# A change to a kernel

A Trainium2 kernel in raw Bass. Each change is traced through the code before it is run; then its result is given, and at the end why.

## The inputs

From the reference program:

~~~python
kernel_name = 'mk_prb_d1_jaxref_r4_e54384'
_drawn_inputs = setup_inputs
def setup_inputs(seed: int=0):
    np.random.seed(seed)
    _w = jnp.asarray
    def _L0_attn_setup():
        import jax, jax.numpy as jnp
        import numpy as np
        NUM_HEADS = 16
        ROPE_BASE = 10000.0
        def _rotate_half(x):
            xr = x.reshape(*x.shape[:-1], -1, 2)
            x1, x2 = (xr[..., 0], xr[..., 1])
            return jnp.stack((-x2, x1), axis=-1).reshape(x.shape)
        def _rope(x):
            hd = x.shape[-1]
            n = x.shape[-2]
            inv_freq = 1.0 / ROPE_BASE ** (jnp.arange(0, hd, 2, dtype=jnp.float32) / hd)
            freqs = jnp.outer(jnp.arange(n, dtype=jnp.float32), inv_freq)
            freqs = jnp.repeat(freqs, 2, axis=-1)
            return x * jnp.cos(freqs) + _rotate_half(x) * jnp.sin(freqs)
        key = jax.random.key(seed)
        k0, k1, k2 = jax.random.split(key, 3)
        B, N, D = (2, 512, 256)
        X = jax.random.normal(k0, (B, N, D), jnp.float32)
        Wqkv = jax.random.normal(k1, (D, 3 * D), jnp.float32) * D ** (-0.5)
        Wout = jax.random.normal(k2, (D, D), jnp.float32) * D ** (-0.5)
        bout = jnp.zeros((D,), jnp.float32)
        return {'X': X, 'Wqkv': Wqkv, 'Wout': Wout, 'bout': bout}
    _L0_attn_in = _L0_attn_setup()
    def _L0_ffn_setup():
        import jax, jax.numpy as jnp
        import numpy as np
        NUM_TRUE = 8
        NUM_NULL = 2
        NUM_EXPERTS = NUM_TRUE + NUM_NULL
        TOP_K = 2
        key = jax.random.key(seed)
        k0, k1, k2 = jax.random.split(key, 3)
        B, S, D = (4, 512, 256)
        inputs = jax.random.normal(k0, (B, S, D), dtype=jnp.float32)
        gate_w = jax.random.normal(k1, (NUM_EXPERTS, D), dtype=jnp.float32) * 0.02
        gate_b = jnp.zeros((NUM_EXPERTS,), dtype=jnp.float32)
        expert_w = jax.random.normal(k2, (NUM_TRUE, D, D), dtype=jnp.float32) * 0.02
        expert_b = jnp.zeros((NUM_TRUE, D), dtype=jnp.float32)
        return {'inputs': inputs, 'gate_w': gate_w, 'gate_b': gate_b, 'expert_w': expert_w, 'expert_b': expert_b}
    _L0_ffn_in = _L0_ffn_setup()
    _d = {'L0_attn_X': _L0_attn_in['X'], 'L0_attn_Wqkv': _L0_attn_in['Wqkv'], 'L0_attn_Wout': _L0_attn_in['Wout'], 'L0_attn_bout': _L0_attn_in['bout'], 'L0_ffn_gate_w': _L0_ffn_in['gate_w'], 'L0_ffn_gate_b': _L0_ffn_in['gate_b'], 'L0_ffn_expert_w': _L0_ffn_in['expert_w'], 'L0_ffn_expert_b': _L0_ffn_in['expert_b']}
    _x0 = _d['L0_attn_X']
    _d['L0_attn_X'] = jax.random.normal(jax.random.fold_in(jax.random.key(seed), 1), (2, 2048, 256), dtype=_x0.dtype)
    del _x0
    return _d
def setup_inputs(seed=0):
    import zlib
    import numpy as np
    out = dict(_drawn_inputs(seed))
    spreads = {'L0_attn_bout': (0.0, 0.1), 'L0_ffn_gate_b': (0.0, 0.1), 'L0_ffn_expert_b': (0.0, 0.1)}
    factors = {}
    for name, (base, spread) in spreads.items():
        noise = np.random.default_rng([zlib.crc32(name.encode()), seed]).standard_normal(out[name].shape)
        drawn = base * np.exp(spread * noise) if base else spread * noise
        out[name] = jnp.asarray(drawn.astype(out[name].dtype))
    for name, factor in factors.items():
        out[name] = (out[name] * factor).astype(out[name].dtype)
    return out
~~~

## The kernel

This version passes the check below. Parts that the changes do not touch are left out, as marked.

~~~python
from contextlib import ExitStack
import numpy as np
import concourse.bass as bass
from concourse import mybir
ALU = mybir.AluOpType
ACT = mybir.ActivationFunctionType
AX = mybir.AxisListType
F32 = mybir.dt.float32
BF16 = mybir.dt.bfloat16
U32 = mybir.dt.uint32
P = 128
B, N, D = 2, 2048, 256
HEADS, HD = 16, 16
EXPERTS, GATES = 8, 10
EPS = 1e-5
SCALE = HD ** -0.5
KC = D // P
TT = N // P
TILES = B * TT
CH = 512
CT = CH // P
CHUNKS = N // CH
QKT = 2 * D // P
HG = 4
# ... lines 25 to 27 left out
BLOCKS = ((3, 0), (2, 1), (1, 2))
PR = sum(n for n, _ in BLOCKS) * HD
MR = 3
LOW = -3.0e38
ONE = 1
def project(nc, x, wqk, wvg, we, be, bout, gb, cos, sin, qk_s, v_s, acc):
    with ExitStack() as ctx:
        sb = lambda n, s, d=F32: ctx.enter_context(nc.sbuf_tensor(n, s, d))
        sems = []
        def sem(n):
            sems.append(ctx.enter_context(nc.semaphore(n)))
            return sems[-1]
        pair = lambda n: [sem(f"{n}{i}") for i in range(2)]
# ... lines 41 to 76 left out
        psT = ctx.enter_context(nc.psum_tensor("psT", [P, 2, CH], F32))
        psQ = ctx.enter_context(nc.psum_tensor("psQ", [P, 2, CH], F32))
        psM = ctx.enter_context(nc.psum_tensor("psM", [P, 2, CH], F32))
        psC = ctx.enter_context(nc.psum_tensor("psC", [P, CH], F32))
# ... lines 81 to 86 left out
        const = sem("const")
# ... lines 88 to 115 left out
        carrier = sem("carrier")
# ... lines 117 to 122 left out
        def _(sp):
# ... lines 124 to 174 left out
        def _(pool):
# ... lines 176 to 212 left out
        def _(act):
# ... lines 214 to 248 left out
        def _(dve):
# ... lines 250 to 257 left out
            def norm_b(base):
                for t in range(CT):
                    dve.wait_ge(dve_step, ONE + base + t + 1)
                    dve.sem_inc(carrier, 1)
                    ins = nc.vector.bn_aggr(mv[:, t, :], stat[:, t, :])
                ins.then_inc(stats, 1)
            def norm_c(s, b, base, before=None):
# ... lines 265 to 269 left out
                for t in range(CT):
                    ins = nc.vector.tensor_scalar(xn[b][:, t, :], xs[b][:, t, :], mv[:, t, 0:1], rstd[:, t:t + 1],
# ... lines 272 to 291 left out
            def gates_b(s, b, base):
# ... lines 293 to 324 left out
                dve.wait_ge(dve_step, ONE + base + 20)
# ... lines 326 to 328 left out
            def combine(s, b, t, base):
                dve.wait_ge(gate_c, ONE + s + 1)
                for n4 in range(EXPERTS // 2):
                    slot, uses = n4 % 2, (EXPERTS // 4) * (CT * s + t)
                    dve.wait_ge(moe_ps, ONE + (EXPERTS // 2) * (CT * s + t) + n4 + 1)
                    e = 2 * n4
                    if n4 > 0:
                        dve.wait_ge(dve_step, ONE + base + n4)
# ... lines 337 to 339 left out
                    if n4 == 0:
                        ins = nc.vector.tensor_scalar(odd[t % 2][:, :], psM[:, slot, D:2 * D],
                                                      c9[b][:, t, e + 1:e + 2], None, ALU.mult)
                    else:
                        dve.wait_ge(moe_read[1 - slot], ONE + uses + (n4 - 1) // 2 + 1)
                        ins = nc.vector.scalar_tensor_tensor(out=odd[t % 2][:, :], in0=psM[:, slot, D:2 * D],
                                                             scalar=c9[b][:, t, e + 1:e + 2], in1=odd[t % 2][:, :],
                                                             op0=ALU.mult, op1=ALU.add)
                    ins.then_inc(moe_read[slot], 1)
                dve.wait_ge(bias_ps, ONE + CT * s + t + 1)
                dve.wait_ge(moe_read[1], ONE + uses + EXPERTS // 4)
                nc.vector.tensor_tensor(odd[t % 2][:, :], psB[:, :], odd[t % 2][:, :], ALU.add
                                        ).then_inc(bias_read, 1)
                dve.wait_ge(dve_step, ONE + base + EXPERTS // 2)
                dve.wait_ge(bias_read, ONE + CT * s + t + 1)
                nc.vector.tensor_tensor(xs[b][:, t, :], xs[b][:, t, :], odd[t % 2][:, :], ALU.add).then_inc(acc_ok, 1)
            GA, GB, CB, NA, NCC = 2, 20, EXPERTS // 2, CT, 1
            FIRST = NA + NCC
            EACH = GA + GB + CT * CB + NA + NCC
            dve.wait_ge(const, ONE + 7)
# ... lines 360 to 363 left out
            def body(j, last):
                dve.wait_ge(trig_in, ONE + 32 * j + 32)
                for b in range(NB):
                    s = 2 * j + b
                    at = FIRST + EACH * s
                    more = not (last and b == 1)
# ... lines 370 to 377 left out
                    at = at + GA + GB
                    if more:
                        norm_a(j + b, 1 - b)
                        norm_b(at)
                        at = at + NA
                    combine(s, b, 0, at)
                    at = at + CB
                    if more:
                        norm_c(s + 1, 1 - b, at, before=s)
                        at = at + NCC
                    for t in range(1, CT):
                        combine(s, b, t, at)
                        at = at + CB
            with dve.Fori(0, CHUNKS - 1) as j:
                body(j, False)
            body(CHUNKS - 1, True)
        @block.tensor
        def _(pe):
            def transposes(s, b):
                pe.wait_ge(xn_ok, ONE + s + 1)
                for k in range(KC):
                    for t in range(CT):
                        ins = pe.transpose(psT[:, k, t * P:(t + 1) * P], xn[b][:, t, k * P:(k + 1) * P], ident[:, :])
                    ins.then_inc(xT_ps, 1)
            pe.wait_ge(const, ONE + 7)
            transposes(0, 0)
            pe.wait_ge(w_in, ONE + 48)
            def body(j, last):
                for b in range(NB):
                    s = 2 * j + b
                    pe.wait_ge(xT_ok, ONE + KC * s + KC)
                    for t in range(CT):
                        if t >= 2:
                            pe.wait_ge(vg_ok, ONE + CT * s + t - 1)
                        for k in range(KC):
                            ins = pe.matmul(psT[:, t % 2, 0:D + GATES], xnT[b][:, k, t * P:(t + 1) * P],
                                            wvg_sb[:, k, :], start=(k == 0), stop=(k == KC - 1))
                        ins.then_inc(vg_ps, 1)
                    for q in range(QKT):
                        pe.wait_ge(rope_ok[(q - 2) % QKT], ONE + s + q // 2)
                        for k in range(KC):
                            ins = pe.matmul(psQ[:, q % 2, :], wqk_sb[:, k, q * P:(q + 1) * P], xnT[b][:, k, :],
                                            start=(k == 0), stop=(k == KC - 1))
                        ins.then_inc(qk_ps, 1)
                    if b == 0:
                        pe.wait_ge(w2_in, ONE + 16 * (EXPERTS + 2))
                    for t in range(CT):
                        for n4 in range(EXPERTS // 2):
                            pe.wait_ge(moe_read[n4 % 2], ONE + (EXPERTS // 4) * (CT * s + t) + n4 // 2)
                            for k in range(KC):
                                ins = pe.matmul(psM[:, n4 % 2, :], xnT[b][:, k, t * P:(t + 1) * P],
                                                we_sb[:, k, n4 * 2 * D:(n4 + 1) * 2 * D],
                                                start=(k == 0), stop=(k == KC - 1))
                            ins.then_inc(moe_ps, 1)
                            if t == 0 and n4 == 1:
                                pe.wait_ge(gate_c, ONE + s + 1)
                                pe.wait_ge(cT_ok, ONE + s)
                                for u in range(CT):
                                    ins = pe.transpose(psC[0:EXPERTS + 1, u * P:(u + 1) * P], c9[b][:, u, :],
                                                       ident[:, :])
                                ins.then_inc(cT_ps, 1)
                        if t == 0:
                            pe.wait_ge(cT_ok, ONE + s + 1)
                        pe.wait_ge(bias_read, ONE + CT * s + t)
                        pe.matmul(psB[:, :], c9T[:, t * P:(t + 1) * P], be_sb[:, :], start=True, stop=True
                                  ).then_inc(bias_ps, 1)
                        if t == 1 and not (last and b == 1):
                            transposes(s + 1, 1 - b)
            with pe.Fori(0, CHUNKS - 1) as j:
                body(j, False)
            body(CHUNKS - 1, True)
def attend(nc, qk_s, v_s, on):
    with ExitStack() as ctx:
        sb = lambda n, s, d=F32: ctx.enter_context(nc.sbuf_tensor(n, s, d))
        sems = []
        def sem(n):
            sems.append(ctx.enter_context(nc.semaphore(n)))
            return sems[-1]
        pair = lambda n: [sem(f"{n}{i}") for i in range(2)]
        quarters = lambda n: [[sem(f"{n}{i}{c}") for c in range(CHUNKS)] for i in range(2)]
        Qs = [sb(f"Qs{i}", [PR + MR, CHUNKS, HG, CH], BF16) for i in range(2)]
# ... lines 459 to 466 stand in the diff
        nmp = sb("nmp", [P, P // MQ, MQ], BF16)
# ... lines 468 to 475 stand in the diff
        psO = ctx.enter_context(nc.psum_tensor("psO", [P, CH], F32))
# ... lines 477 to 492 stand in the diff
        units = [(c, kt) for c in reversed(range(CHUNKS)) for kt in range(CT * c + CT)]
        NU = len(units)
        diag = [kt - CT * c if kt >= CT * c else None for c, kt in units]
        q0s = [0 if d is None else d * P for d in diag]
        ends = [u for u, (c, kt) in enumerate(units) if kt == CT * c + CT - 1]
        PER_BANK = [len(range(i, NU * HG, SB)) for i in range(SB)]
# ... lines 499 to 538 stand in the diff
                row = 0
                for n, p in BLOCKS:
                    rows = slice(row, row + n * HD)
                    row += n * HD
                    sp.dma_start(Qs[r][rows, c, :, :].rearrange("r h n -> r (h n)"),
                                 qk_s[0, g, 0:n, :, c, :, :].rearrange("p d h n -> (p d) (h n)")
                                 ).then_inc(kv_in[r][c], 16)
                    src = qk_s[1, g, p, :, c, :, :].rearrange("d h n -> d (h n)")
                    sp.dma_start(Ks[r][rows, c, :, :].rearrange("r h n -> r (h n)"),
# ... lines 548 to 574 stand in the diff
        @block.gpsimd
# ... lines 576 to 587 stand in the diff
                                        pattern=[[-1, P]], channel_multiplier=1).then_inc(const, 1)
            def body(j):
                for r in range(2):
                    g = 2 * j + r
                    for u, (c, kt) in enumerate(units):
                        if diag[u] is not None:
                            for h in range(HG):
                                n = u * HG + h
                                pool.wait_ge(s_read[n % SB], ONE + PER_BANK[n % SB] * g + n // SB + 1)
                            v = probs[u % 2][:, :, q0s[u]:q0s[u] + P]
                            pool.sem_inc(carrier, 1)
                            nc.gpsimd.affine_select(out=v, in_=v, compare_op=ALU.is_ge, fill=0.0, base=0,
                                                    pattern=[[0, HG], [1, P]], channel_multiplier=-1
                                                    ).then_inc(masked, 1)
            with pool.Fori(0, GROUPS // 2) as j:
# ... lines 603 to 616 stand in the diff
                        for h in range(HG):
                            n = u * HG + h
                            act.wait_ge(s_ps, ONE + NU * HG * g + n + 1)
                            nc.scalar.activation(probs[u % 2][:, h, q0:CH], psS[:, n % SB, q0:CH], ACT.Exp,
                                                 scale=SCALE).then_inc(s_read[n % SB], 1)
                        if u - 1 in ends:
                            copy_out(ends.index(u - 1))
                    copy_out(CHUNKS - 1)
            with act.Fori(0, GROUPS // 2) as j:
                body(j)
# ... lines 627 to 637 stand in the diff
                nc.vector.tensor_copy(nmp[:, 0, :], nm[:, :]).then_inc(m_step, 1)
                dve.wait_ge(m_step, ONE + at + 2)
                nc.vector.tensor_tensor(nm[:, :], nm[:, :], nmp[:, 0, :], ALU.subtract).then_inc(m_step, 1)
                dve.wait_ge(m_step, ONE + at + 3)
# ... lines 642 to 732 stand in the diff
                    more = not (last and r == 1)
                    def scores(u, h):
                        n, q0 = u * HG + h, q0s[u]
                        c, kt = units[u]
                        if h == 0 and kt == 0:
                            pe.wait_ge(m_in[r][c], ONE + 16 * (j + 1))
                        pe.wait_ge(s_read[n % SB], ONE + PER_BANK[n % SB] * g + n // SB)
                        pe.matmul(psS[:, n % SB, q0:CH], Ks[r][:, kt // CT, h, kt % CT * P:(kt % CT + 1) * P],
                                  Qs[r][:, c, h, q0:CH], start=True, stop=True).then_inc(s_ps, 1)
                    def pv(u):
                        c, kt = units[u]
                        q0, end = q0s[u], u in ends
                        if diag[u] is None:
                            for h in range(HG):
                                n = u * HG + h
                                pe.wait_ge(s_read[n % SB], ONE + PER_BANK[n % SB] * g + n // SB + 1)
# ... lines 749 to 788 stand in the diff
def output(nc, wout, acc, on, out):
    with ExitStack() as ctx:
        sem = lambda n: ctx.enter_context(nc.semaphore(n))
        wo = ctx.enter_context(nc.sbuf_tensor("wo", [P, KC, D], F32))
        ident = ctx.enter_context(nc.sbuf_tensor("ident_c", [P, P], F32))
        aT = [ctx.enter_context(nc.sbuf_tensor(f"aT{i}", [P, KC, P], F32)) for i in range(2)]
        psT = ctx.enter_context(nc.psum_tensor("psT_c", [P, 4, CH], F32))
        ps = ctx.enter_context(nc.psum_tensor("ps", [P, 4, CH], F32))
        w_in = sem("wo_in")
        eye = sem("eye")
        t_ps = sem("t_ps")
        t_ok = sem("t_ok")
        o_ps = sem("o_ps")
        o_add = sem("o_add")
        o_out = sem("o_out")
        block = ctx.enter_context(nc.Block())
        @block.sync
        def _(sp):
            sp.dma_start(wo[:, :, :], wout.rearrange("(k p) n -> p k n", p=P)).then_inc(w_in, 16)
            for c in range(TILES // CT):
                sp.wait_ge(o_add, CT * (c + 1))
                sp.dma_start(out[c // CHUNKS, c % CHUNKS * CH:(c % CHUNKS + 1) * CH, :]
                             .rearrange("(t p) d -> p t d", p=P), acc[:, c * CT:(c + 1) * CT, :]).then_inc(o_out, 16)
            sp.wait_ge(o_out, 16 * TILES // CT)
        @block.gpsimd
        def _(pool):
            nc.gpsimd.memset(ident[:, :], 0.0).then_inc(eye, 1)
            pool.wait_ge(eye, 1)
            nc.gpsimd.affine_select(out=ident[:, :], in_=ident[:, :], compare_op=ALU.not_equal, fill=1.0, base=0,
                                    pattern=[[-1, P]], channel_multiplier=1).then_inc(eye, 1)
        @block.tensor
        def _(pe):
            def turn(t):
                if t >= 4:
                    pe.wait_ge(t_ok, t - 3)
                for k in range(KC):
                    ins = pe.transpose(psT[:, t % 4, k * P:(k + 1) * P], on[:, t // TT * KC + k, t % TT, :], ident[:, :])
                ins.then_inc(t_ps, 1)
            pe.wait_ge(eye, 2)
            pe.wait_ge(w_in, 16)
            turn(0)
            for t in range(TILES):
                if t + 1 < TILES:
                    turn(t + 1)
# ... lines 833 to 835 left out
                for k in range(KC):
                    ins = pe.matmul(ps[:, t % 4, 0:D], aT[t % 2][:, k, :], wo[:, k, :],
                                    start=(k == 0), stop=(k == KC - 1))
                ins.then_inc(o_ps, 1)
        @block.scalar
        def _(act):
            for t in range(TILES):
# ... lines 843 to 845 left out
                nc.scalar.copy(aT[t % 2][:, :, :].rearrange("p k n -> p (k n)"), psT[:, t % 4, 0:D]).then_inc(t_ok, 1)
        @block.vector
        def _(dve):
            for t in range(TILES):
                dve.wait_ge(o_ps, t + 1)
                nc.vector.tensor_tensor(acc[:, t, :], ps[:, t % 4, 0:D], acc[:, t, :], ALU.add).then_inc(o_add, 1)
def build(nc, x, wqk, wvg, wout, bout, gb, we, be, cos, sin, out):
    qk_s = nc.dram_tensor("qk_scratch", [2, GROUPS, 3, HD, CHUNKS, HG, CH], BF16, kind="Internal").ap()
    v_s = nc.dram_tensor("v_scratch", [GROUPS, P, TT, HG * VW], F32, kind="Internal").ap()
    with nc.sbuf_tensor("acc", [P, TILES, D], F32) as acc:
        project(nc, x, wqk, wvg, we, be, bout, gb, cos, sin, qk_s, v_s, acc)
        with nc.sbuf_tensor("on", [P, B * KC, TT, P], F32) as on:
            attend(nc, qk_s, v_s, on)
            output(nc, wout, acc, on, out)
def rotary_tables():
    inv = (1.0 / np.float32(10000.0) ** (np.arange(0, HD, 2, dtype=np.float32) / np.float32(HD))).astype(np.float32)
    f = np.arange(N, dtype=np.float32)[None, :] * np.tile(np.repeat(inv, 2), P // HD)[:, None]
    sign = np.where(np.arange(P) % 2 == 0, -1.0, 1.0).astype(np.float32)[:, None]
    return np.cos(f).astype(np.float32), (np.sin(f) * sign).astype(np.float32)
def kernel(L0_attn_X, L0_attn_Wqkv, L0_attn_Wout, L0_attn_bout, L0_ffn_gate_w, L0_ffn_gate_b, L0_ffn_expert_w,
# ... lines 866 to 868 left out
    wqkv = np.asarray(L0_attn_Wqkv)
# ... lines 870 to 889 left out
~~~

## The check

Each version is built for the chip and then run in the instruction-level simulator with its race detector on. The run must end, and the outputs must be finite and agree with the reference within bounds. A version can fail by a data race, a semaphore race, a deadlock, NaN or inf, wrong values, a read of memory that it has not written, or a refusal by the build. The simulator fills memory that was never written with NaN and refuses most reads of bytes that still belong to an earlier tile.

## Change 1, to the kernel above

~~~diff
--- before.py
+++ after.py
@@ -459,8 +459,8 @@
         Ks = [sb(f"Ks{i}", [PR + MR, CHUNKS, HG, CH], BF16) for i in range(2)]
         Vs = [sb(f"Vs{i}", [P, TT, HG * VW]) for i in range(2)]
         probs = [sb(f"probs{i}", [P, HG, CH]) for i in range(2)]
-        causal = sb("causal", [P, 2 * CH], BF16)
-        trash = sb("trash", [P, 2, 2 * CH], BF16)
+        causal = sb("causal", [P, P], BF16)
+        ones = sb("ones", [P, CH], BF16)
         MQ = HG * CT
         blk = sb("blk", [P, CHUNKS * MQ, 2])
         nm = sb("nm", [P, MQ])
@@ -468,8 +468,8 @@
         nmT = [sb(f"nmT{i}", [MR * MQ, P], BF16) for i in range(2)]
         identb = sb("identb", [P, P], BF16)
         identf = sb("identf", [P, P])
-        ot = [sb(f"ot{i}", [P, CH]) for i in range(2)]
-        rs = sb("rs", [P, CT, HG])
+        ot = sb("ot", [P, CH])
+        rs = sb("rs", [P, 2, CT, HG])
         SB = 3
         psS = ctx.enter_context(nc.psum_tensor("psS", [P, SB, CH], F32))
         psP = ctx.enter_context(nc.psum_tensor("psP", [P, 2, 2 * CH], F32))
@@ -477,16 +477,16 @@
         kv_in = quarters("kv_in")
         m_in = quarters("m_in")
         const = sem("const_b")
+        blank = ctx.enter_context(nc.semaphore("blank"))
+        one_rows = sem("one_rows")
         s_ps = sem("s_ps")
         s_read = [sem(f"s_read{i}") for i in range(SB)]
         masked = sem("masked")
         pv_ok = pair("pv_ok")
         o_copied = sem("o_copied")
-        oT_ps = pair("oT_ps")
         r_ok = sem("r_ok")
-        o_norm = sem("o_norm")
-        first_ps = pair("first_ps")
-        first_ok = pair("first_ok")
+        item_ps = pair("item_ps")
+        item_ok = pair("item_ok")
         m_step = sem("m_step")
         carrier = sem("carrier_b")
         pool_b = sem("pool_b")
@@ -499,40 +499,141 @@
         PER_SLOT = NU // 2
         DG = sum(d is not None for d in diag)
         LOADS = 2 * len(BLOCKS) + 1
-        items = []
-        pending = None
-        LATER = 4
-        for c in reversed(range(CHUNKS)):
-            chunk = []
-            for h in range(HG):
-                for qt in range(c * CT, c * CT + CT):
-                    keys = (qt + 1) * P
-                    if qt >= 2 * CT:
-                        chunk.append((h, qt, 0, 2 * CH, False))
-                        chunk.append((h, qt, 2 * CH, keys - 2 * CH, True))
+        W = 2 * CH
+        def of_chunk(ahead, c):
+            head, full = [], []
+            for qt in range(c * CT, c * CT + CT):
+                k0 = W if qt * P >= W else 0
+                keys = (qt + 1) * P - k0
+                nh = 4 if keys <= W // 4 else 2 if keys <= W // 2 else 1
+                head += [("q", ahead, qt, h, nh, k0, keys, True) for h in range(0, HG, nh)]
+                if k0:
+                    full += [("q", ahead, qt, h, 1, 0, W, False) for h in range(HG)]
+            return head + full
+        LATER = 3
+        def with_m(chunks, carried):
+            seq = []
+            for ahead, c in chunks:
+                its = of_chunk(ahead, c)
+                if carried is not None:
+                    its.insert(LATER, ("m",) + carried)
+                seq += its
+                carried = (ahead, c)
+            return seq
+        first_items = with_m([(1, 3), (1, 0)], None)
+        NF = len(first_items)
+        def schedule(more):
+            queue = with_m([(0, 2), (0, 1)] + ([(1, 3), (1, 0)] if more else []), (0, 0))
+            if not more:
+                queue.append(("m", 0, 1))
+            LAT = 120
+            inf = float("inf")
+            order = []
+            t, act, dve, pool = 0.0, 0.0, 0.0, 0.0
+            slot_free = [0.0, 0.0]
+            parts_at = {(0, 0): 0.0}
+            m_at = {3: 0.0, 0: 0.0}
+            s_end, read_end, pv_end, mask_end, copied = {}, {}, {}, {}, {}
+            acts = []
+            for u in range(NU):
+                acts += [("e", u, h) for h in range(HG)]
+                if u - 1 in ends:
+                    acts.append(("c", u - 1))
+            acts.append(("c", NU - 1))
+            ns = nv = n_item = 0
+            outs = []
+            last_q = {}
+            for it in queue:
+                if it[0] == "q":
+                    last_q[it[1], it[2] // CT] = it
+            while ns < NU * HG or nv < NU or queue or outs or acts:
+                while acts:
+                    kind, u = acts[0][:2]
+                    if kind == "e":
+                        h = acts[0][2]
+                        if (u, h) not in s_end or (u >= 2 and u - 2 not in pv_end):
+                            break
+                        act = max(act, s_end[u, h] + LAT, pv_end.get(u - 2, 0.0) + LAT) + (CH - q0s[u]) * 0.833 + 60
+                        read_end[u, h] = act
+                        if h == HG - 1:
+                            if diag[u] is not None:
+                                pool = max(pool, act + LAT) + 700
+                                mask_end[u] = pool
+                            else:
+                                mask_end[u] = act
                     else:
-                        chunk.append((h, qt, 0, keys, True))
-            if pending is not None:
-                chunk.insert(LATER, ("m", pending))
-            pending = c
-            items += chunk
-        items.append(("m", 0))
-        last_of = {}
-        for n, it in enumerate(items):
-            if it[0] != "m":
-                last_of[it[1] // CT] = n
-        NI = len(items)
-        assert NI % 2 == 0
-        START = 3
-        cost = np.cumsum([200 if i[0] == "m" else i[3] + 70 for i in items])
-        ucost = np.cumsum([0] * START + [CH - q for q in q0s[START:]])
-        plan = [[] for _ in range(NU)]
-        for n, c in enumerate(cost):
-            plan[int(np.searchsorted(ucost, (c - 1) / cost[-1] * ucost[-1]))].append(n)
-        plan[NU - 1].remove(NI - 1)
+                        if u not in pv_end:
+                            break
+                        act = max(act, pv_end[u] + LAT) + 490
+                        copied[u] = act
+                        outs.append(u)
+                    acts.pop(0)
+                n = n_item
+                slot = n % 2
+                item, item_at = None, inf
+                if outs and (copied[outs[0]] + LAT <= max(t, slot_free[slot]) or not queue):
+                    item, item_at = ("o", 0, units[outs[0]][0]), max(slot_free[slot], copied[outs[0]] + LAT)
+                elif queue:
+                    item = queue[0]
+                    item_at = slot_free[slot]
+                    if item[0] == "m":
+                        item_at = max(item_at, parts_at[item[1:]] + LAT)
+                s_at = pv_at = inf
+                if ns < NU * HG:
+                    u, h = divmod(ns, HG)
+                    s_at = 0.0
+                    if ns >= SB:
+                        s_at = read_end.get(divmod(ns - SB, HG), inf) + LAT
+                    if units[u][1] == 0:
+                        s_at = max(s_at, m_at.get(units[u][0], inf))
+                if nv < NU:
+                    pv_at = mask_end.get(nv, inf) + LAT
+                    if units[nv][1] == 0 and nv:
+                        pv_at = max(pv_at, copied.get(nv - 1, inf) + LAT)
+                at = min(item_at, s_at, pv_at)
+                t = max(t, at)
+                if item_at <= t:
+                    if item[0] == "q":
+                        cols = item[4] * item[6]
+                        cost, work = cols * 0.417 + (60 * item[4] if item[7] else 0) + 20, cols * 1.042 + 70
+                    elif item[0] == "m":
+                        cost, work = 60, 200
+                    else:
+                        cost, work = 480, 900
+                    t += cost
+                    dve = max(dve, t + LAT) + work
+                    slot_free[slot] = dve + LAT
+                    if item[0] == "m":
+                        m_at[item[2] if item[1] == 0 else -1] = dve + 2800
+                    if item[0] == "q" and last_q[item[1], item[2] // CT] is item:
+                        dve += 1000
+                        parts_at[item[1], item[2] // CT] = dve
+                    outs.pop(0) if item[0] == "o" else queue.pop(0)
+                    order.append(item)
+                    n_item += 1
+                elif pv_at <= t:
+                    t += (CH - q0s[nv]) * 1.75 + 30
+                    pv_end[nv] = t
+                    order.append(("pv", nv))
+                    nv += 1
+                else:
+                    t += (CH - q0s[ns // HG]) * 0.417 + 5
+                    s_end[divmod(ns, HG)] = t
+                    order.append(("s",) + divmod(ns, HG))
+                    ns += 1
+            return order
+        orders = {more: schedule(more) for more in (True, False)}
+        is_item = lambda x: x[0] in "qmo"
+        lists = {more: [x for x in orders[more] if is_item(x)] for more in orders}
+        NI = len(lists[True])
+        assert NI % 2 == 0, (NI, NF, orders[True])
+        M_PARTS = {(0, 2): 2, (0, 1): 3, (1, 3): 4, (1, 0): 5}
+        M_TURN = {(0, 0): 1, (0, 2): 2, (0, 1): 3, (1, 3): 4}
+        def slot_of(n):
+            return (NF + n) % 2
+        def uses(g, n):
+            return NI // 2 * g + (NF + n) // 2
         block = ctx.enter_context(nc.Block())
-        def q_rows(r, h, qt):
-            return Qs[r][0:PR, qt // CT, h, qt % CT * P:(qt % CT + 1) * P]
         @block.sync
         def _(sp):
             def load(g, r, c):
@@ -548,27 +649,30 @@
                                  src.unsqueeze(0).to_broadcast([n, HD, HG * CH])).then_inc(kv_in[r][c], 16)
                 sp.dma_start(Vs[r][:, c * CT:(c + 1) * CT, :],
                              v_s[g, :, c * CT:(c + 1) * CT, :]).then_inc(kv_in[r][c], 16)
-            def store_m(g, r, c):
-                n = items.index(("m", c))
-                sp.wait_ge(first_ok[n % 2], ONE + NI // 2 * g + n // 2 + 1)
+            def store_m(slot, count, turn, r, c):
+                sp.wait_ge(item_ok[slot], ONE + count + 1)
                 sp.dma_start(Qs[r][PR:PR + MR, c, :, :].rearrange("r h n -> r (h n)"),
-                             nmT[c % 2][:, :]).then_inc(m_in[r][c], 16)
-            for r in range(2):
-                for c in reversed(range(CHUNKS)):
-                    load(r, r, c)
+                             nmT[turn % 2][:, :]).then_inc(m_in[r][c], 16)
             for c in reversed(range(CHUNKS)):
-                store_m(0, 0, c)
+                load(0, 0, c)
+            n = first_items.index(("m", 1, 3))
+            store_m(n % 2, n // 2, 0, 0, 3)
+            for c in reversed(range(CHUNKS)):
+                load(1, 1, c)
             def body(j, last):
                 for r in range(2):
                     g = 2 * j + r
-                    for n, c in enumerate(reversed(range(CHUNKS))):
-                        if not last:
-                            u = ends[n]
+                    more = not (last and r == 1)
+                    n = 0
+                    for x in orders[more]:
+                        if x[0] == "m":
+                            store_m(slot_of(n), uses(g, n), M_TURN[x[1:]], r ^ x[1], x[2])
+                        elif x[0] == "pv" and x[1] in ends and not last:
+                            u = x[1]
                             sp.wait_ge(pv_ok[u % 2], ONE + PER_SLOT * g + u // 2 + 1)
                             sp.sem_inc(carrier, 1)
-                            load(g + 2, r, c)
-                        if not (last and r == 1):
-                            store_m(g + 1, 1 - r, c)
+                            load(g + 2, r, units[u][0])
+                        n += is_item(x)
             with sp.Fori(0, GROUPS // 2 - 1) as j:
                 body(j, False)
             body(GROUPS // 2 - 1, True)
@@ -576,12 +680,11 @@
         def _(pool):
             for every in sems:
                 pool.sem_inc(every, ONE)
+            nc.gpsimd.memset(causal[:, :], 0.0).then_inc(pool_b, 1)
             nc.gpsimd.memset(identb[:, :], 0.0).then_inc(pool_b, 1)
             nc.gpsimd.memset(identf[:, :], 0.0).then_inc(pool_b, 1)
-            nc.gpsimd.memset(causal[:, :], 0.0).then_inc(pool_b, 1)
             pool.wait_ge(pool_b, ONE + 3)
-            tri = causal[:, 2 * CH - P:2 * CH]
-            nc.gpsimd.affine_select(out=tri, in_=tri, compare_op=ALU.is_ge, fill=LOW, base=0,
+            nc.gpsimd.affine_select(out=causal[:, :], in_=causal[:, :], compare_op=ALU.is_ge, fill=LOW, base=0,
                                     pattern=[[-1, P]], channel_multiplier=1).then_inc(const, 1)
             for eye in (identb, identf):
                 nc.gpsimd.affine_select(out=eye[:, :], in_=eye[:, :], compare_op=ALU.not_equal, fill=1.0, base=0,
@@ -603,14 +706,19 @@
                 body(j)
         @block.scalar
         def _(act):
+            act.wait_ge(blank, 1)
+            for r in range(2):
+                nc.scalar.copy(Ks[r][PR:PR + MR, :, :, :].rearrange("r c h n -> r (c h) n"),
+                               ones[PR:PR + MR, :].unsqueeze(1).to_broadcast([MR, CHUNKS * HG, CH])
+                               ).then_inc(one_rows, 1)
             def body(j):
                 for r in range(2):
                     g = 2 * j + r
                     def copy_out(n):
-                        u, i, use = ends[n], n % 2, 2 * g + n // 2
+                        u = ends[n]
                         act.wait_ge(pv_ok[u % 2], ONE + PER_SLOT * g + u // 2 + 1)
-                        act.wait_ge(oT_ps[i], ONE + use)
-                        nc.scalar.copy(ot[i][:, :], psO[:, :]).then_inc(o_copied, 1)
+                        act.wait_ge(r_ok, ONE + CHUNKS * g + n)
+                        nc.scalar.copy(ot[:, :], psO[:, :]).then_inc(o_copied, 1)
                     for u, (c, kt) in enumerate(units):
                         q0 = q0s[u]
                         act.wait_ge(pv_ok[u % 2], ONE + PER_SLOT * g + u // 2)
@@ -627,11 +735,10 @@
         @block.vector
         def _(dve):
             MS = 5
-            def parts(g, c):
-                at = MS * (CHUNKS * g + CHUNKS - 1 - c)
-                n = last_of[c]
-                for k in (n - 1, n):
-                    dve.wait_ge(first_ok[k % 2], ONE + NI // 2 * g + k // 2 + 1)
+            def parts(turn, c, waits):
+                at = MS * turn
+                for slot, count in waits:
+                    dve.wait_ge(item_ok[slot], ONE + count + 1)
                 nc.vector.tensor_reduce(nm[:, :], blk[:, c * MQ:(c + 1) * MQ, :], AX.X, ALU.max, negate=True
                                         ).then_inc(m_step, 1)
                 dve.wait_ge(m_step, ONE + at + 1)
@@ -642,91 +749,108 @@
                 nc.vector.tensor_copy(nmp[:, 1, :], nm[:, :]).then_inc(m_step, 1)
                 dve.wait_ge(m_step, ONE + at + 4)
                 nc.vector.tensor_tensor(nmp[:, 2, :], nm[:, :], nmp[:, 1, :], ALU.subtract).then_inc(m_step, 1)
-            def first(g, n, before):
-                slot = n % 2
-                dve.wait_ge(first_ps[slot], ONE + NI // 2 * g + n // 2 + 1)
-                if items[n][0] == "m":
-                    c = items[n][1]
-                    sm, count = before(c)
-                    if sm is not None:
-                        dve.wait_ge(sm, ONE + 16 * count)
-                    nc.vector.tensor_copy(nmT[c % 2][:, :], psP[0:MR * MQ, slot, :].bitcast(BF16)[:, 0:P]
-                                          ).then_inc(first_ok[slot], 1)
-                    return
-                h, qt, k0, keys, last = items[n]
-                m = blk[:, qt // CT * MQ + h * CT + qt % CT, int(last):int(last) + 1]
-                if last:
-                    dve.sem_inc(carrier, 1)
-                    ins = nc.vector.tensor_tensor_reduce(trash[:, slot, 0:keys], psP[:, slot, 0:keys],
-                                                         causal[:, 2 * CH - keys:2 * CH], 1.0, LOW,
-                                                         ALU.add, ALU.max, m)
-                else:
-                    ins = nc.vector.tensor_reduce(m, psP[:, slot, 0:keys], AX.X, ALU.max)
-                ins.then_inc(first_ok[slot], 1)
-                if n == last_of[qt // CT]:
-                    parts(g, qt // CT)
-            def normalise(j, r, n):
-                g = 2 * j + r
-                c, at = CHUNKS - 1 - n, CHUNKS * g + n
-                t = psO[:, :].rearrange("p (t h w) -> p t h w", t=CT, h=HG)
-                dve.wait_ge(oT_ps[n % 2], ONE + 2 * g + n // 2 + 1)
-                nc.vector.reciprocal(rs[:, :, :], t[:, :, :, HD]).then_inc(r_ok, 1)
+            def reduce(item, slot):
+                _, _, qt, h, nh, k0, keys, last = item
+                row = qt // CT * MQ + h * CT + qt % CT
+                nc.vector.tensor_reduce(blk[:, row:row + (nh - 1) * CT + 1:CT, int(last)],
+                                        psP[:, slot, :].rearrange("p (h n) -> p h n", h=nh)[:, :, 0:keys],
+                                        AX.X, ALU.max).then_inc(item_ok[slot], 1)
+            def turned(slot, turn):
+                nc.vector.tensor_copy(nmT[turn % 2][:, :], psP[0:MR * MQ, slot, :].bitcast(BF16)[:, 0:P]
+                                      ).then_inc(item_ok[slot], 1)
+            def normalise(j, r, n, c, slot):
+                at = CHUNKS * (2 * j + r) + n
+                t = psP[:, slot, 0:CH].rearrange("p (t h w) -> p t h w", t=CT, h=HG)
+                nc.vector.reciprocal(rs[:, n % 2, :, :], t[:, :, :, HD]).then_inc(r_ok, 1)
                 dve.wait_ge(r_ok, ONE + at + 1)
                 dst = on[:, bass.ds(j, 1), c * CT:(c + 1) * CT, r * GR:(r + 1) * GR].rearrange("p o t (h w) -> p (o t) h w", h=HG)
                 nc.vector.tensor_tensor(dst, t[:, :, :, 0:HD],
-                                        rs[:, :, :].unsqueeze(3).to_broadcast([P, CT, HG, HD]), ALU.mult
-                                        ).then_inc(o_norm, 1)
-            nc.vector.memset(blk[:, :, :], LOW).then_inc(const, 1)
-            nc.vector.memset(nmp[:, :, :], 0.0).then_inc(const, 1)
-            for r in range(2):
-                nc.vector.memset(Ks[r][PR:PR + MR, :, :, :], 1.0).then_inc(const, 1)
-            dve.wait_ge(const, ONE + 7)
-            for n in range(NI):
-                first(0, n, lambda c: (m_in[0][c + 2], 1) if c < 2 else (None, 0))
+                                        rs[:, n % 2, :, :].unsqueeze(3).to_broadcast([P, CT, HG, HD]), ALU.mult
+                                        ).then_inc(item_ok[slot], 1)
+            nc.vector.memset(ones[:, :], 1.0).then_inc(blank, 1)
+            nc.vector.memset(blk[:, :, :], LOW).then_inc(blank, 1)
+            nc.vector.memset(nmp[:, :, :], 0.0).then_inc(blank, 1)
+            dve.wait_ge(blank, 3)
+            done = {}
+            for n, item in enumerate(first_items):
+                dve.wait_ge(item_ps[n % 2], ONE + n // 2 + 1)
+                if item[0] == "m":
+                    turned(n % 2, 0)
+                    continue
+                reduce(item, n % 2)
+                c = item[2] // CT
+                if not any(x[0] == "q" and x[2] // CT == c for x in first_items[n + 1:]):
+                    done[c] = n
+                    parts((3, 0).index(c), c, [(k % 2, k // 2) for k in (n - 1, n)])
             def body(j, last):
                 for r in range(2):
                     g = 2 * j + r
-                    def before(c):
-                        return (m_in[1 - r][c + 2], j + r + 1) if c < 2 else (m_in[r][c - 2], j + 1)
                     more = not (last and r == 1)
-                    for u in range(NU):
-                        todo = list(plan[u]) if more else []
-                        if todo:
-                            first(g + 1, todo.pop(0), before)
-                        if u - 2 in ends:
-                            normalise(j, r, ends.index(u - 2))
-                        for n in todo:
-                            first(g + 1, n, before)
-                    if more:
-                        first(g + 1, NI - 1, before)
-                    normalise(j, r, CHUNKS - 1)
+                    items = lists[more]
+                    for n, item in enumerate(items):
+                        slot = slot_of(n)
+                        dve.wait_ge(item_ps[slot], ONE + uses(g, n) + 1)
+                        if item[0] == "q":
+                            reduce(item, slot)
+                            key = (item[1], item[2] // CT)
+                            if not any(x[0] == "q" and (x[1], x[2] // CT) == key for x in items[n + 1:]):
+                                parts(4 * g + M_PARTS[key], key[1], [(slot_of(k), uses(g, k)) for k in (n - 1, n)])
+                        elif item[0] == "m":
+                            ahead, c = item[1:]
+                            if c == 0:
+                                dve.wait_ge(m_in[1 - r][1], ONE + 16 * (j + r))
+                            elif c == 2:
+                                dve.wait_ge(m_in[r][3], ONE + 16 * (j + 1))
+                            elif c == 1:
+                                dve.wait_ge(m_in[r][0], ONE + 16 * (j + 1))
+                            else:
+                                dve.wait_ge(m_in[r][2], ONE + 16 * (j + 1))
+                            turned(slot, M_TURN[item[1:]])
+                        else:
+                            normalise(j, r, CHUNKS - 1 - item[2], item[2], slot)
             with dve.Fori(0, GROUPS // 2 - 1) as j:
                 body(j, False)
             body(GROUPS // 2 - 1, True)
         @block.tensor
         def _(pe):
-            def first(g, r, n):
-                slot = n % 2
-                if items[n][0] == "m":
-                    pe.wait_ge(m_step, ONE + 5 * (CHUNKS * g + CHUNKS - items[n][1]))
-                    pe.wait_ge(first_ok[slot], ONE + NI // 2 * g + n // 2)
-                    pe.transpose(psP[:, slot, :].bitcast(BF16)[:, 0:P], nmp[:, :, :].rearrange("p m n -> p (m n)"),
-                                 identb[:, :]).then_inc(first_ps[slot], 1)
-                    return
-                h, qt, k0, keys, last = items[n]
-                pe.wait_ge(first_ok[slot], ONE + NI // 2 * g + n // 2)
-                for k in range(0, keys, CH):
-                    w = min(CH, keys - k)
-                    ins = pe.matmul(psP[:, slot, k:k + w], q_rows(r, h, qt), Ks[r][0:PR, (k0 + k) // CH, h, 0:w],
-                                    start=True, stop=True)
-                ins.then_inc(first_ps[slot], 1)
-            def arrived(j, r):
-                for c in range(CHUNKS):
-                    pe.wait_ge(kv_in[r][c], ONE + 16 * LOADS * (j + 1))
-            pe.wait_ge(const, ONE + 7)
-            arrived(0, 0)
-            for n in range(NI):
-                first(0, 0, n)
+            def scores_q(item, slot, r):
+                _, _, qt, h0, nh, k0, keys, last = item
+                for i in range(nh):
+                    h, at = h0 + i, i * (W // nh)
+                    q = Qs[r][0:PR, qt // CT, h, qt % CT * P:(qt % CT + 1) * P]
+                    cuts = [k for k in (0, CH) if k < keys - (P if last else 0)]
+                    for k in cuts:
+                        w = min(CH, keys - (P if last else 0) - k)
+                        c, off = divmod(k0 + k, CH)
+                        ins = pe.matmul(psP[:, slot, at + k:at + k + w], q, Ks[r][0:PR, c, h, off:off + w],
+                                        start=True, stop=True)
+                    if last:
+                        k = keys - P
+                        c, off = divmod(k0 + k, CH)
+                        pe.matmul(psP[:, slot, at + k:at + k + P], q, Ks[r][0:PR, c, h, off:off + P],
+                                  start=True, stop=False)
+                        ins = pe.matmul(psP[:, slot, at + k:at + k + P], identb[:, :], causal[:, :],
+                                        start=False, stop=True)
+                ins.then_inc(item_ps[slot], 1)
+            def turn_m(slot, turn):
+                pe.wait_ge(m_step, ONE + 5 * (turn + 1))
+                pe.sem_inc(carrier, 1)
+                pe.transpose(psP[:, slot, :].bitcast(BF16)[:, 0:P], nmp[:, :, :].rearrange("p m n -> p (m n)"),
+                             identb[:, :]).then_inc(item_ps[slot], 1)
+            def arrived(count, r, chunks):
+                for c in chunks:
+                    pe.wait_ge(kv_in[r][c], ONE + 16 * LOADS * count)
+            pe.wait_ge(const, ONE + 3)
+            arrived(1, 0, (3, 2))
+            for n, item in enumerate(first_items):
+                pe.wait_ge(item_ok[n % 2], ONE + n // 2)
+                if item[0] == "m":
+                    turn_m(n % 2, 0)
+                    continue
+                if n == [x[0] == "q" and x[5] == 0 for x in first_items].index(True):
+                    arrived(1, 0, (1, 0))
+                scores_q(item, n % 2, 0)
+            pe.wait_ge(one_rows, ONE + 2)
             def body(j, last):
                 for r in range(2):
                     g = 2 * j + r
@@ -749,40 +873,36 @@
                         else:
                             pe.wait_ge(masked, ONE + DG * g + sum(d is not None for d in diag[:u]) + 1)
                         if kt == 0:
-                            pe.wait_ge(o_norm, ONE + CHUNKS * g + (CHUNKS - 1 - c))
+                            pe.wait_ge(o_copied, ONE + CHUNKS * g + (CHUNKS - 1 - c))
                         for h in range(HG):
                             ins = pe.matmul(psO[h * VW:(h + 1) * VW, q0:CH], Vs[r][:, kt, h * VW:(h + 1) * VW],
                                             probs[u % 2][:, h, q0:CH], start=(kt == 0), stop=end,
                                             tile_position=(0, h * VW))
                         ins.then_inc(pv_ok[u % 2], 1)
-                    def turn(n):
-                        pe.wait_ge(o_copied, ONE + CHUNKS * g + n + 1)
-                        for t in range(CT):
-                            ins = pe.transpose(psO[:, t * P:(t + 1) * P], ot[n % 2][:, t * P:(t + 1) * P],
-                                               identf[:, :])
-                        ins.then_inc(oT_ps[n % 2], 1)
-                    for u in range(NU):
-                        todo = list(plan[u]) if more else []
-                        if u == START and more:
-                            arrived(j + r, 1 - r)
-                        scores(u, 0)
-                        scores(u, 1)
-                        if todo:
-                            first(g + 1, 1 - r, todo.pop(0))
-                        if u - 2 in ends:
-                            turn(ends.index(u - 2))
-                        scores(u, 2)
-                        if todo:
-                            first(g + 1, 1 - r, todo.pop(0))
-                        scores(u, 3)
-                        if u > 0:
-                            pv(u - 1)
-                        while todo:
-                            first(g + 1, 1 - r, todo.pop(0))
-                    if more:
-                        first(g + 1, 1 - r, NI - 1)
-                    pv(NU - 1)
-                    turn(CHUNKS - 1)
+                    n, here = 0, False
+                    for x in orders[more]:
+                        if x[0] == "s":
+                            scores(x[1], x[2])
+                            continue
+                        if x[0] == "pv":
+                            pv(x[1])
+                            continue
+                        slot = slot_of(n)
+                        if x[0] == "q" and x[1] == 1 and not here:
+                            arrived(j + r + 1, 1 - r, range(CHUNKS))
+                            here = True
+                        pe.wait_ge(item_ok[slot], ONE + uses(g, n))
+                        if x[0] == "q":
+                            scores_q(x, slot, r ^ x[1])
+                        elif x[0] == "m":
+                            turn_m(slot, 4 * g + M_TURN[x[1:]])
+                        else:
+                            pe.wait_ge(o_copied, ONE + CHUNKS * g + (CHUNKS - 1 - x[2]) + 1)
+                            for t in range(CT):
+                                ins = pe.transpose(psP[:, slot, t * P:(t + 1) * P], ot[:, t * P:(t + 1) * P],
+                                                   identf[:, :])
+                            ins.then_inc(item_ps[slot], 1)
+                        n += 1
             with pe.Fori(0, GROUPS // 2 - 1) as j:
                 body(j, False)
             body(GROUPS // 2 - 1, True)
~~~

### Trace

1. Hunks in order.
 - Buffers: `causal` becomes [P, P]; `trash` goes; `ones` [P, CH] BF16 is new; `ot` becomes single; `rs` becomes double.
 - Semaphores: `blank` (outside `sems`) and `one_rows` are new; `item_ps`/`item_ok` replace `first_*`; `oT_ps` and `o_norm` go.
 - `schedule` builds one PE order of "s", "pv" and items "q", "m", "o"; `slot_of` and `uses` index the two `psP` slots.
 - SP: `store_m` and loads follow that order.
 - Pool: `causal` is a triangle only; `const` gets 3.
 - ACT: it writes the `Ks` one-rows and `copy_out` waits `r_ok`.
 - DVE: `reduce`, `turned`, `normalise` on `psP`.
 - PE: `scores_q` adds the mask by matmul; output transposes move from `psO` to `psP`.

2. Item counts. With W = 1024, chunk 0 gives 1+1+2+2 = 6 items, chunk 1 gives 16, chunk 2 gives 6+16 = 22, chunk 3 gives 16+16 = 32. `first_items` is 32+6 plus one "m", so NF = 39, with the "m" at index 35. `lists[True]` is 22+16+32+6 = 76, plus 4 "m" and 4 "o", so 84, and `assert NI % 2 == 0` holds. `lists[False]` is 38+2+1+4 = 45, used only for the last group.

3. Does the slot arithmetic survive odd NF? Global index i = 39+n. At g=0, n=0: slot 1, `uses` = 19. Indices 1,3,…,37 are 19 earlier slot-1 items, so `pe.wait_ge(item_ok[slot], ONE + uses(g, n))` asks for all of them. At g=1, n=0 it is 42+19 = 61; slot-1 items before index 123 number 61. Each item raises `item_ok` once (`reduce`, `turned`, or the multiply of `normalise`). Reuse of a slot is closed.

4. PSUM placement. For nh=4, `at` = 0, 256, 512, 768 with keys ≤ 256; for nh=2, 0 and 512 with keys ≤ 512. For nh=1, keys=640: cut 0 is 512 wide, the last block is 512:640. For keys=1024: 0:512, 512:896, 896:1024, or 0:512 and 512:1024 where `last` is False. No matmul crosses a bank. The key slice `off:off + w` stays within 512, as k0 is 0 or 1024. `reduce` reads exactly the written `0:keys` of each head. Total banks are 3+4+1 = 8.

5. Can `start=True, stop=False` and then `start=False` lose its partial sum? The Trainium skill's PSUM page says a first matmul clears the bits of the whole bank in its quadrants but not data, and the next one adds where bits are set. The two matmuls of a pair are adjacent on PE and address the same 128 columns; no other start comes between them. Earlier finished columns only lose bits, and nothing adds to them later. `identb`ᵀ·`causal` is `causal[i, j]`, 0 for j ≤ i and -3.0e38 above; this is finite in bf16, as are its products with zero. Every row keeps its diagonal. Legal and right.

6. `blk`. h=0, nh=4 writes rows qt%4, +4, +8, +12, which is `h * CT + qt % CT`. Column 0 of chunks 0 and 1 is never reduced into; the memset to LOW supplies it, behind `dve.wait_ge(blank, 3)`. `parts` waits for the last two items, one per slot, and each slot's counts are in order.

7. Start-up. `blank` gets increments from one in-order engine, with `ones` first, so `act.wait_ge(blank, 1)` means `ones` is written. It is outside the ONE bias, and its waits are unbiased. `one_rows` gets ONE plus 2 and PE waits ONE+2, so all three are required. `Ks` rows 96:99 are read only by `scores`, after that wait; first items read `0:PR`. `const` gets 3 increments, all Pool, and PE waits ONE+3. Could a DVE wait on `item_ps` be met by the bias in place of a real item? It needs ONE+1, and PE increments only after `const`, which follows the bias.

8. Arrivals. LOADS = 7. Head items of chunk 3 have k0=1024 and read keys of chunks 2 and 3: `arrived(1, 0, (3, 2))`. The first k0=0 item is index 16, preceded by `arrived(1, 0, (1, 0))`. In a body, `arrived(j + r + 1, 1 - r, …)`: g=0 needs count 1 of buffer 1; g=1 needs count 2 of buffer 0, loaded as g+2 during g=0. Items (0,2) and (0,1) use data checked earlier.

9. Does a load overwrite operands still needed? `load(g + 2, r, 3)` waits for the pv of unit 15. Remaining items with ahead=0 are chunk 2 or 1, reading keys of chunks ≤ 2. `load(…, 2)` follows unit 27, whose scores needed `m_in[r][2]`, hence all (0,2) items. The skill's PSUM page states that matmuls start and complete in program order, so `pv_ok` covers earlier reads. Closed.

10. m turns. First: turns 0 (chunk 3) and 1 (chunk 0). Group g: parts 4g+2..4g+5; transposes 4g+1..4g+4; (1,0) of g is turn 4g+5 = (0,0) of g+1. Each `parts` has five `m_step` increments and PE waits 5*(turn+1). Each "m" but the one appended at the end of the last group's queue sits three items into the next chunk, so DVE's `turned` precedes the next rewrite of `nmp`.
 `nmT` reuse: turn 4g+1 follows 4g-1, stored to `m_in[1-r][1]`, count j for r=0 and j+1 for r=1: `16 * (j + r)`. Turn 4g+2 follows 4g: `m_in[r][3]`. Turn 4g+3: `m_in[r][0]`. Turn 4g+4: `m_in[r][2]`, all j+1. These match the code.
 The destination `r ^ x[1]` is last read for its chunk two groups before the group that the "m" serves, behind PE order.

11. Output path. `copy_out` n waits `r_ok` ≥ ONE+4g+n, so the reciprocal of n-1 has run, so its transposes have read `ot`. Next-chunk pv waits `o_copied` before rewriting `psO`; nothing else writes `psO` now. `normalise` multiplies one PSUM and one SBUF input. `rs` alternates, and r_ok orders the read.

12. Can the orders deadlock? The scheduler places scores only after `read_end` and `m_at`, pv after `mask_end` and `copied`, and "o" after `copied`. It omits the `r_ok` wait of `copy_out`, so the question is whether an "o" can stay behind the next copy. It is chosen once `copied + LAT <= max(t, slot_free)`; successive ends 15, 27, 35 and 39 are at least four units apart. For 35 and 39 even a late "o" is safe: both then come in order after pv 39, and "o" 2 needs only copy 2. SP walks the same order as PE, so its pv wait before a store concerns a pv already issued earlier. DVE's `m_in` waits concern stores of two turns back. No cycle appears.

13. Weighing. SBUF shrinks. Operands traced are legal, including the ACT copy starting at partition 96. The riskiest new access is the accumulating mask matmul into a `psP` bank shared by several starts; it closes on the adjacent `start=True`/`start=False` pair over identical columns. Next is the single `ot`, closed by `act.wait_ge(r_ok, ONE + CHUNKS * g + n)`. The forecast is a pass, with residual risk in the unhandled scheduling order.

Verdict before the run: it passes the check (chance of passing: 83 in 100).

### Result

The version passed the check.

## Why change 1 passed

A near version failed with a semaphore race:

~~~text
SemaphoreRace: Activation (I-3384) waits for semaphore $178 blank >= 2, which can be met by DVE (I-4895) (incremented it to 1), DVE (I-4896) (incremented it to 2) and also by DVE (I-4895) (incremented it to 1), Pool (I-2963) (incremented it to 4): on hardware the wait may pass after either.
~~~

From that version to this one:

~~~diff
--- before.py
+++ after.py
@@ -470,5 +470,5 @@
         identf = sb("identf", [P, P])
         ot = sb("ot", [P, CH])
-        rs = sb("rs", [P, CT, HG])
+        rs = sb("rs", [P, 2, CT, HG])
         SB = 3
         psS = ctx.enter_context(nc.psum_tensor("psS", [P, SB, CH], F32))
@@ -478,5 +478,5 @@
         m_in = quarters("m_in")
         const = sem("const_b")
-        blank = sem("blank")
+        blank = ctx.enter_context(nc.semaphore("blank"))
         one_rows = sem("one_rows")
         s_ps = sem("s_ps")
@@ -707,5 +707,5 @@
         @block.scalar
         def _(act):
-            act.wait_ge(blank, ONE + 1)
+            act.wait_ge(blank, 1)
             for r in range(2):
                 nc.scalar.copy(Ks[r][PR:PR + MR, :, :, :].rearrange("r c h n -> r (c h) n"),
@@ -762,14 +762,14 @@
                 at = CHUNKS * (2 * j + r) + n
                 t = psP[:, slot, 0:CH].rearrange("p (t h w) -> p t h w", t=CT, h=HG)
-                nc.vector.reciprocal(rs[:, :, :], t[:, :, :, HD]).then_inc(r_ok, 1)
+                nc.vector.reciprocal(rs[:, n % 2, :, :], t[:, :, :, HD]).then_inc(r_ok, 1)
                 dve.wait_ge(r_ok, ONE + at + 1)
                 dst = on[:, bass.ds(j, 1), c * CT:(c + 1) * CT, r * GR:(r + 1) * GR].rearrange("p o t (h w) -> p (o t) h w", h=HG)
                 nc.vector.tensor_tensor(dst, t[:, :, :, 0:HD],
-                                        rs[:, :, :].unsqueeze(3).to_broadcast([P, CT, HG, HD]), ALU.mult
+                                        rs[:, n % 2, :, :].unsqueeze(3).to_broadcast([P, CT, HG, HD]), ALU.mult
                                         ).then_inc(item_ok[slot], 1)
             nc.vector.memset(ones[:, :], 1.0).then_inc(blank, 1)
             nc.vector.memset(blk[:, :, :], LOW).then_inc(blank, 1)
             nc.vector.memset(nmp[:, :, :], 0.0).then_inc(blank, 1)
-            dve.wait_ge(blank, ONE + 3)
+            dve.wait_ge(blank, 3)
             done = {}
             for n, item in enumerate(first_items):
~~~

The fragile place is start-up, where every semaphore made by `sem(...)` also gets a bias from Pool in `for every in sems: pool.sem_inc(every, ONE)`. ACT's wait must be met by the first DVE memset alone. `blank = ctx.enter_context(nc.semaphore("blank"))` keeps `blank` out of `sems`, so only the three DVE memsets raise it. `act.wait_ge(blank, 1)` can then be met only by the memset of `ones`, the first of them.

The near version had `blank = sem("blank")` and `act.wait_ge(blank, ONE + 1)`, which is a wait for 2 out of 4 increments from two engines. Its message names both ways to reach 2: the two DVE increments I-4895 and I-4896, or I-4895 with Pool I-2963. Pool's increment came last in that run, taking the count to 4. The rule, from the message, is that one wait may not be met by different sets of increments.

In that version `dve.wait_ge(blank, ONE + 3)` needed all 4 increments, and `one_rows` at ONE + 2 likewise needs its whole count, so neither is open in that way. Both routes to 2 include the `ones` memset, so wrong data from that wait is unlikely on a chip; not run there. The `rs` edit in the same diff is not named by the message.

The trace in hindsight. The forecast was right. Step 7 decided it: "It is outside the ONE bias, and its waits are unbiased", with all three increments from one in-order engine and `ones` first. It did not spell out that a biased partial wait could be met two ways, and step 13 ranked the mask matmul and the single `ot` as riskier than this start-up wait.

Recounted: NF = 39, 84 and 45 items, 61 earlier slot-1 items at g=1, 8 PSUM banks, and the four `m_in` waits.

Step 12 rested partly on an estimate of the order that `schedule` returns, since it omits the `r_ok` wait; the run settles that doubt for the checker. The mask accumulation of step 5 also passed in the simulator, which settles nothing about the chip.

To carry over. When a semaphore receives a start-up bias from one engine and counts from another, check every wait below its full total: unless each increment that the wait did not count is ordered after the wait or after the increments that it counted, different increments may be able to meet it.
